# A change to a kernel

A Trainium2 kernel in raw Bass. Each change is traced through the code before it is run; then its result is given, and at the end why.

## The inputs

From the reference program:

~~~python
kernel_name = 'mk_flamingo_gated_d4_seqx_r4_29f625'
~~~

The reference program's inputs, by name, type and shape:

~~~text
x: float32 [16, 128, 256]
ctx_1024: float32 [16, 128, 256]
mask_Bx1xSxS2_ik1: int32 [16, 1, 128, 128]
g_xattn: float32 [4]
g_ffn: float32 [4]
L0_xattn_W_q: float32 [256, 256]
L0_xattn_b_q: float32 [256]
L0_xattn_W_k: float32 [256, 256]
L0_xattn_b_k: float32 [256]
L0_xattn_W_v: float32 [256, 256]
L0_xattn_b_v: float32 [256]
L0_xattn_W_o: float32 [256, 256]
L0_xattn_b_o: float32 [256]
L0_ffn_gate_w: float32 [16, 256]
L0_ffn_w1: float32 [16, 256, 128]
L0_ffn_w3: float32 [16, 256, 128]
L0_ffn_w2: float32 [16, 128, 256]
L1_xattn_W1: float32 [256, 256]
L1_xattn_b1: float32 [256]
L1_xattn_W2: float32 [256, 256]
L1_xattn_b2: float32 [256]
L1_xattn_gamma: float32 [256]
L1_xattn_beta: float32 [256]
L1_ffn_wqkv: float32 [2, 256, 1536]
L1_ffn_q_scale: float32 [2, 64]
L1_ffn_k_scale: float32 [2, 64]
L1_ffn_wo: float32 [2, 512, 256]
L1_ffn_ln_g: float32 [2, 256]
L1_ffn_ln_b: float32 [2, 256]
L1_ffn_w1: float32 [2, 256, 1364]
L1_ffn_b1: float32 [2, 1364]
L1_ffn_w2: float32 [2, 682, 256]
L1_ffn_b2: float32 [2, 256]
L2_xattn_W_kv: float32 [256, 512]
L2_xattn_W_q: float32 [256, 256]
L2_xattn_W_proj: float32 [256, 256]
L2_xattn_b_proj: float32 [256]
L2_ffn_gate_w: float32 [16, 256]
L2_ffn_w1: float32 [16, 256, 256]
L2_ffn_w2: float32 [16, 256, 256]
L2_ffn_shared_gu: float32 [512, 256]
L2_ffn_shared_down: float32 [256, 256]
L3_xattn_Wq: float32 [256, 256]
L3_xattn_bq: float32 [256]
L3_xattn_Wk: float32 [256, 256]
L3_xattn_bk: float32 [256]
L3_xattn_Wv: float32 [256, 256]
L3_xattn_bv: float32 [256]
L3_xattn_Wo: float32 [256, 256]
L3_xattn_bo: float32 [256]
L3_xattn_phase: float32 [16, 1, 1]
L3_ffn_w_freq_real: float32 [256, 256]
L3_ffn_w_freq_imag: float32 [256, 256]
L3_ffn_bias: float32 [256]
~~~

## The kernel

This version passes the check below. Parts that the changes do not touch are left out, as marked.

~~~python
from contextlib import ExitStack
import numpy as np
import concourse.bass as bass
from concourse import mybir
P = 128
NB, S, D = 16, 128, 256
KC = D // P
E, TOPK = 16, 4
GT = 512
NG = NB * S // GT
TPG = GT // P
H16, DH = 16, 16
LH, LD = 8, 64
INNER = LH * LD
# ... lines 15 to 22 left out
UNIT_GLU, UNIT_ONE = 3 * D, 2 * D
L0F = E * UNIT_GLU
UNITS1 = -(-HID // P)
WQKV, WO1 = KC * 3 * INNER, INNER // P * D
L1F = WQKV + WO1 + UNITS1 * UNIT_GLU
L2F = 2 * UNIT_GLU + 2 * E * UNIT_ONE
MLP1 = 2 * KC * D
ARENA = 2 * L1F + MLP1
MLP1_AT = 2 * L1F
assert L2F <= ARENA and L0F <= MLP1_AT
HEADS_W = 4 * KC * D
SLOT = HEADS_W + 6 + D
C_IDENT, C_PARITY, C_SHIFT, C_CAUSAL, C_ROPE = 0, P, 3 * P, 4 * P, 5 * P
C_BASE = C_ROPE + 4 * LD
# ... lines 37 to 39 left out
REGION = NB * S + P
TILES = (NB * S * TOPK + E * (P - 1)) // P
FULL = NB * S * TOPK // P
SPARE = TILES - FULL
# ... lines 44 to 46 left out
BATCHES = tuple((i, 2) for i in range(0, NB - 2, 2)) + ((NB - 2, 1), (NB - 1, 1))
# ... lines 48 to 50 left out
ROW = D + META
COLS1X, ROWS1X = 3 * KC, 3 * D
COLS1F, ROWS1F = 2 * KC + 2 * UNITS1, D + 2 * LD
# ... lines 54 to 56 left out
def run_pipeline(eng, pieces, count=NB):
    low, high = min(off for _, off in pieces), max(off for _, off in pieces)
# ... lines 59 to 69 left out
def at(fn, g):
    return lambda s: fn(s, g)
def after(eng, sem, value, s=None, first=0):
    if s is not None and isinstance(s.n, int) and s.n < first:
        return
    if isinstance(value, int) and value <= 0:
        return
    eng.wait_ge(sem, value)
def last(s):
    return isinstance(s.n, int) and s.n == NB - 1
def seq(t, s):
    if isinstance(s.n, int):
        return t[:, s.n, :]
    return t[:, bass.ds(s.n, 1), :].rearrange("p a d -> p (a d)")
class Phase:
# ... lines 85 to 87 left out
        self.ctx, self.work, self.signals = ExitStack(), ExitStack(), ExitStack()
    def __enter__(self):
        return self
    def sb(self, name, shape, dt=F32):
        return self.ctx.enter_context(self.nc.sbuf_tensor(f"{self.name}_{name}", shape, dt))
    def ps(self, name, shape, dt=F32):
        return self.ctx.enter_context(self.nc.psum_tensor(f"{self.name}_{name}", shape, dt))
    def sem(self, name):
        s = self.signals.enter_context(self.nc.semaphore(f"{self.name}_{name}"))
        self.sems.append(s)
        return s
    def semaphores(self, names):
        return [self.sem(n) for n in names.split()]
# ... lines 101 to 114 left out
class Core:
    def __init__(self, nc, ctx, dram):
        self.nc, self.dram = nc, dram
        def sb(name, shape, dt=F32):
            return ctx.enter_context(nc.sbuf_tensor(name, shape, dt))
        self.X = sb("X", [P, NB, D])
        self.slot = sb("slot", [P, SLOT])
        self.arena = sb("arena", [P, ARENA])
        self.consts = sb("consts", [P, CONSTS])
        self.gates = sb("gates", [P, 8])
        self.stats = sb("stats", [P, NB, 12])
        self.mean, self.rstd, self.var, self.tmp = (sb(n, [P, NB]) for n in ("mean", "rstd", "var", "tmp"))
# ... lines 127 to 129 left out
        self.half = sb("half", [P, 1])
        self.zero = sb("zero", [P, ROW])
        self.s_zero = ctx.enter_context(nc.semaphore("zeros_ready"))
        self.mv = sb("mv", [P, NB, 2])
        self.gatew = sb("gatew", [P, 2, KC, E])
        self.vec1x = sb("vec1x", [P, COLS1X + ROWS1X])
        self.vec1f = sb("vec1f", [P, 2, COLS1F + ROWS1F])
        self.ident = self.consts[:, C_IDENT:C_IDENT + P]
# ... lines 138 to 177 stand in the diff
        self.eng, self.sem, self.base, self.n = eng, sem, base, 0
    def __call__(self, ins, wait=True):
        ins.then_inc(self.sem, 1)
        self.n += 1
        if wait:
            self.eng.wait_ge(self.sem, self.base + self.n)
MAGIC = float(0x5F3759DF)
def guess_rsqrt(vec, y, v):
# ... lines 186 to 193 left out
def finish_stats(nc, link, c, groups, eps):
    v = nc.vector
    parts = c.stats[:, :, 0:3 * groups].rearrange("p b (g s) -> p b g s", s=3)
    means, m2 = parts[:, :, :, 1], parts[:, :, :, 2]
    dev, var, t = c.dev[:, :, 0:groups], c.var[:, :], c.tmp[:, :]
    link(v.tensor_reduce(c.mean[:, :], means, AXX, ALU.add))
    link(v.tensor_scalar(c.mean[:, :], c.mean[:, :], 1.0 / groups, None, ALU.mult))
    link(v.tensor_tensor(dev, means, c.mean[:, :].unsqueeze(2).broadcast_to([P, NB, groups]), ALU.subtract))
    link(v.tensor_tensor(dev, dev, dev, ALU.mult))
    link(v.tensor_reduce(t, dev, AXX, ALU.add))
    link(v.tensor_reduce(var, m2, AXX, ALU.add))
    link(v.tensor_scalar(var, var, 1.0 / D, eps, ALU.mult, ALU.add))
    link(v.scalar_tensor_tensor(var, t, 1.0 / groups, var, ALU.mult, ALU.add))
    rsqrt(v, link, c.rstd[:, :], var, t)
def normalize(nc, c, dst, src, s):
    return nc.vector.tensor_scalar(dst, src, per_seq(c.mean, s), per_seq(c.rstd, s), ALU.subtract, ALU.mult)
# ... lines 210 to 213 left out
class Route:
    def __init__(self, nc, ctx, sems, name, gate, which, unit, keep):
        self.name, self.gate, self.which, self.unit, self.keep = name, gate, which, unit, keep
        def sb(n, shape, dt=F32):
            return ctx.enter_context(nc.sbuf_tensor(f"{n}_{name}", shape, dt))
        self.hr = sb("hr", [P, RING, ROW])
        self.place = sb("place", [P, NB, TOPK], U32)
        self.carry = sb("carry", [P, 2, E])
        self.ends, self.table = sb("ends", [1, E], I32), sb("table", [1, 2 * P], I32)
        self.xT = sb("xT", [P, KC, (NB if keep else 2) * P])
        self.rows = nc.dram_tensor(f"rows_{name}", (E * REGION + SPARE * P, ROW), F32).ap()
        self.outs = nc.dram_tensor(f"outs_{name}", (TILES * P + NB * S * TOPK, D), F32).ap()
        def sem(n):
            return sems.enter_context(nc.semaphore(f"{n}_{name}"))
        self.s_sent = [sem(f"sent{i}") for i in range(RING)]
        self.s_out = [sem(f"out{i}") for i in range(YR)]
        self.s_empty, self.s_place = sem("emptied"), sem("place")
    def turned(self, n):
# ... lines 232 to 241 left out
def root(nc, pool, c, s, s_mv, s_root, eps):
# ... lines 243 to 251 left out
def fetch(sp, r, s, into, done):
    rows = r.outs[TILES * P + s.n * S * TOPK:TILES * P + (s.n + 1) * S * TOPK].rearrange("(t j) d -> t j d", j=TOPK)
    sp.dma_start(into, rows).then_inc(done, 16)
def gather_in(nc, pool, c, s, got, s_got, s_sum):
    pool.wait_ge(s_got, 16 * (s.n // 3) + 16)
    for j in range(TOPK):
        after(pool, s_sum, TOPK * s.n + j)
        nc.gpsimd.tensor_tensor(c.X[:, s.n, :], got[:, j], c.X[:, s.n, :], ALU.add).then_inc(s_sum, 1)
def each_round(pieces, first=-2, final=NB + 2):
    for t in range(first, final):
        for fn, off in pieces:
            if 0 <= t + off < NB:
                fn(Step(t + off, (t + off) % 2, (t + off) // 2))
def heads_attention(nc, c, name, gate, mask=None, loads=(), route=None, gathered=None):
    with Phase(nc, name) as ph:
        W = c.slot[:, 0:HEADS_W].rearrange("p (m k n) -> p m k n", m=4, k=KC)
        wq, wk, wv, wo = W[:, 0], W[:, 1], W[:, 2], W[:, 3]
        cols = c.slot[:, HEADS_W:HEADS_W + 6]
        bq, bk, bv, bo = cols[:, 0:2], cols[:, 2:4], cols[:, 4:6], c.slot[:, HEADS_W + 6:SLOT]
        hn = ph.sb("hn", [P, 2, D])
        hT, cT, qT, kc = (ph.sb(n, [P, 2, KC, P]) for n in ("hT", "cT", "qT", "kc"))
        kEO = ph.sb("kEO", [P, 2, KC, 2, P])
        vx = ph.sb("vx", [P, 2, H16, 32])
# ... lines 275 to 277 left out
        oS = ph.sb("oS", [P, 4, P])
        rs = ph.sb("rs", [P, H16])
        on, oT = ph.sb("on", [P, D]), ph.sb("oT", [P, KC, P])
        bvb = ph.sb("bvb", [P, KC, P])
        gbo = ph.sb("gbo", [P, D])
        bq4 = ph.sb("bq4", [P, KC])
        if mask is not None:
            spare = c.arena[:, L0F:MLP1_AT]
            mi = spare[:, 0:NB * P].bitcast(I32).rearrange("p (b k) -> p b k", b=NB)
            low = spare[:, NB * P:NB * P * 3 // 2].bitcast(BF16).rearrange("p (b k) -> p b k", b=NB)
        if route is not None:
# ... lines 289 to 291 left out
            sel = ph.sb("sel", [P, NB + len(BATCHES), E], BF16)
            slots = ph.sb("slots", [P, 2, E])
            count = ph.sb("count", [P, 2, 2, 8 + E])
            total = ph.sb("total", [P, 2])
        if gathered is not None:
            got = ph.sb("got", [P, 3, TOPK, D])
        psS = ph.ps("psS", [P, 4, 512])
        psP = ph.ps("psP", [P, 2, 512])
# ... lines 300 to 316 stand in the diff
            return q, first, size, slice(0, size)
# ... lines 318 to 330 stand in the diff
            if route is not None:
# ... lines 332 to 347 stand in the diff
                    ins = nc.gpsimd.tensor_tensor(kEO[:, s.p, :, eo], kc[:, s.p],
                                                  c.parity[:, eo, :].unsqueeze(1).broadcast_to([P, KC, P]), ALU.mult)
                ins.then_inc(s_k, 1)
            def output_bias(s):
                pool.wait_ge(s_ln, s.n + 1)
                nc.gpsimd.tensor_tensor(seq(c.X, s), seq(c.X, s), gbo[:, :], ALU.add).then_inc(s_xb, 1)
            def gather(s):
                gather_in(nc, pool, c, s, got[:, s.n % 3], s_got[s.n % 3], s_sum)
            def roots(s):
                root(nc, pool, c, s, s_mv, s_root, 1e-5)
# ... lines 358 to 380 stand in the diff
                                         low[:, s.n, :].unsqueeze(1).broadcast_to([P, 4, P]),
                                         start=True, stop=False, skip_group_check=True)
                for k in range(KC):
                    for g in range(4):
                        if k == 0 and mask is None:
                            after(pe, s_exp, s.n * 4 - 3 + g)
                        r = slice(32 * g, 32 * g + 32)
                        mm = nc.tensor.matmul(psS[:, g, k * 256:(k + 1) * 256], qT[r, s.p, k], kEO[r, s.p, k],
                                              start=(mask is None), stop=True, skip_group_check=True)
                        if k == KC - 1:
                            mm.then_inc(s_S, 1)
            def turn_in(s):
                pe.wait_ge(s_ln, s.n + 1)
# ... lines 394 to 398 left out
                mm.then_inc(s_T, 1)
# ... lines 400 to 405 left out
            def keys(s):
                pe.wait_ge(s_ctx[s.p], s.h * 16 + 16)
                pe.wait_ge(s_hT, s.n + 1)
                project(wk, cT, s, s_K)
            def queries(s):
                pe.wait_ge(s_kc, s.n + 1)
                project(wq, hT, s, s_Q)
            def values_in(s):
# ... lines 414 to 416 left out
                mm.then_inc(s_V, 1)
            def turn(s, g):
                pe.wait_ge(s_exp, s.n * 4 + g + 1)
                if g == 0:
                    pe.wait_ge(s_vx, min(s.n + 2, NB))
# ... lines 422 to 425 left out
                    if route is not None:
                        after(pe, s_lo, s.n - 2)
                if g > 1:
                    pe.wait_ge(s_pT1 if g % 2 else s_pT0, s.n * 2 + 1)
                for j in range(4):
                    mm = nc.tensor.transpose(psP[:, g % 2, j * P:(j + 1) * P], pr[:, s.p, g, j * P:(j + 1) * P], c.ident)
                mm.then_inc(s_pt, 1)
            def weigh(s, g):
# ... lines 434 to 439 stand in the diff
                mm.then_inc(s_pv, 1)
            def turn_back(s):
                pe.wait_ge(s_oS, s.n + 1)
                for g in range(4):
                    mm = nc.tensor.transpose(psB[:, g * P:(g + 1) * P], oS[:, g], c.ident)
                mm.then_inc(s_bk, 1)
            def turn_out(s):
# ... lines 447 to 458 left out
            def route_turn(s):
                pe.wait_ge(s_hr, s.n + 1)
                pe.wait_ge(s_vx, min(s.n + 5, NB))
# ... lines 462 to 473 left out
            def rank(s):
# ... lines 475 to 478 left out
                pe.wait_ge(s_q, min(s.n + 7, NB))
# ... lines 480 to 488 left out
            each_round([(scores, 0)] + [(logits, -4)] * (route is not None)
                       + [(at(turn, 0), -1), (at(turn, 1), -1), (turn_out, -2), (keys, 1),
                          (at(weigh, 0), -1), (at(weigh, 1), -1), (at(turn, 2), -1), (at(turn, 3), -1), (queries, 1),
                          (at(weigh, 2), -1), (at(weigh, 3), -1), (values_in, 1)]
                       + [(rank, -5)] * (route is not None) + [(output, -2), (turn_back, -1)]
                       + [(route_turn, -3)] * (route is not None) + [(turn_in, 2)], low_t, high_t)
        @block.scalar
# ... lines 496 to 502 stand in the diff
                for j in range(4):
                    ins = nc.scalar.activation(pr[:, s.p, g, j * P:(j + 1) * P], psS[:, g, j * P:(j + 1) * P], ACT.Exp,
                                               bias=nmx[:, s.p, 4 * g + j:4 * g + j + 1])
                ins.then_inc(s_exp, 1)
            def turned(s, g):
                act.wait_ge(s_pt, s.n * 4 + g + 1)
                after(act, s_pv, s.n * 4 - 3 + g)
                nc.scalar.activation(pT[:, g], psP[:, 1], ACT.Copy).then_inc(s_pT1, 1)
            def keys(s):
                act.wait_ge(s_K, s.n + 1)
                after(act, s_k, s.n - 1)
                for k in range(KC):
                    ins = nc.scalar.activation(kc[:, s.p, k], psA[:, k * P:(k + 1) * P], ACT.Identity, bias=bk[:, k:k + 1])
                ins.then_inc(s_kc, 1)
            def output(s):
                act.wait_ge(s_pv, s.n * 4 + 4)
                after(act, s_bk, s.n)
                nc.scalar.activation(oS[:, :, :].rearrange("p g q -> p (g q)"), psB[:, :], ACT.Copy).then_inc(s_oS, 1)
            def logits(s):
# ... lines 522 to 524 left out
                nc.scalar.activation(lg[:, q % 2, s.n - BATCHES[q][0]], psP[:, 1, 0:E], ACT.Copy).then_inc(s_lo, 1)
# ... lines 526 to 531 left out
            def route_rows(s):
                act.wait_ge(s_root, 3 * s.n + 3)
                after(act, r.s_sent[s.n % RING], 64 * (s.n // RING))
                nc.scalar.activation(r.hr[:, s.n % RING, 0:D], c.X[:, s.n, :], ACT.Identity, scale=c.rstd[:, s.n:s.n + 1],
                                     bias=c.tmp[:, s.n:s.n + 1]).then_inc(s_hr, 1)
            def values_in(s):
                act.wait_ge(s_V, s.n + 1)
                after(act, s_pv, s.n * 4 - 4)
                nc.scalar.activation(vx[:, s.p, :, 0:DH], psP[:, 0, 0:D].rearrange("p (h d) -> p h d", h=H16),
                                     ACT.Copy).then_inc(s_vx, 1)
            def route_in(s):
# ... lines 543 to 545 left out
                nc.scalar.activation(r.turned(s.n), psP[:, 0, 0:D].rearrange("p (k t) -> p k t", k=KC),
                                     ACT.Copy).then_inc(s_ri, 1)
            each_round([(logits, -4)] * (route is not None)
                       + [(at(turned, 1), -1), (at(exps, 0), 0), (keys, 1), (at(turned, 3), -1), (at(exps, 1), 0)]
                       + [(weights, -5), (route_rows, -3)] * (route is not None)
                       + [(values_in, 1), (output, -1), (at(exps, 2), 0), (at(exps, 3), 0)]
                       + [(route_in, -3)] * (route is not None), low_t, high_t)
        @block.vector
        def _(dve):
# ... lines 555 to 582 stand in the diff
                nc.vector.bn_stats(c.stats[:, s.n, 0:6], c.X[:, s.n, :]).then_inc(s_st, 1)
                moments(nc, dve, c, s, s_st, s_mv)
            def rows_in(s):
                dve.wait_ge(s_T, s.n + 1)
                after(dve, s_Q, s.n - 1)
                nc.vector.tensor_copy(hT[:, s.p].rearrange("p k t -> p (k t)"), psA[:, 0:D]).then_inc(s_hT, 1)
            def queries(s):
                dve.wait_ge(s_Q, s.n + 1)
                after(dve, s_S, s.n * 4 - 4)
                for k in range(KC):
                    ins = nc.vector.tensor_scalar(qT[:, s.p, k], psA[:, k * P:(k + 1) * P], DH ** -0.5, bq4[:, k:k + 1],
                                                  ALU.mult, ALU.add)
                ins.then_inc(s_q, 1)
            def tops(s, g):
                dve.wait_ge(s_S, s.n * 4 + g + 1)
                nc.vector.tensor_reduce(nmx[:, s.p, 4 * g:4 * g + 4], psS[:, g].rearrange("p (h k) -> p h k", h=4),
                                        AXX, ALU.max, negate=True).then_inc(s_mx, 1)
            def turned(s, g):
# ... lines 601 to 603 left out
            def divide(s):
                o = psB[:, :].rearrange("p (h e) -> p h e", h=H16)
                dve.wait_ge(s_bk, s.n + 1)
                nc.vector.reciprocal(rs[:, :], o[:, :, DH]).then_inc(s_rs, 1)
                dve.wait_ge(s_rs, s.n + 1)
                after(dve, s_ot, s.n)
                nc.vector.tensor_tensor(on[:, :].rearrange("p (h d) -> p h d", h=H16), o[:, :, 0:DH],
                                        rs[:, :].unsqueeze(2).broadcast_to([P, H16, DH]), ALU.mult).then_inc(s_on, 1)
            def turned_out(s):
                dve.wait_ge(s_ot, s.n + 1)
                after(dve, s_out, s.n)
                nc.vector.tensor_copy(oT[:, :, :].rearrange("p k t -> p (k t)"), psB[:, 0:D]).then_inc(s_oT, 1)
            def output(s):
# ... lines 617 to 621 left out
                ins = nc.vector.bn_stats(seq(c.stats, s)[:, 0:6], seq(c.X, s))
# ... lines 623 to 642 left out
            def shares(s):
# ... lines 644 to 664 left out
                nc.vector.scalar_tensor_tensor(r.hr[:, ring, D + E:ROW], n[:, 1, :, 8:], -1.0,
                                               c.consts[:, C_TOKEN + first:C_TOKEN + first + size].unsqueeze(2)
                                               .broadcast_to([P, size, E]), ALU.add, ALU.add).then_inc(r.s_place, 1)
            def put_down(s):
                if s.n not in LASTS:
                    return
                q, first, size, own = batch(s)
                h = q % 2
                dve.wait_ge(s_rank, q + 1)
                dve.wait_ge(s_sel, q + 1)
                ranks = psA[:, 256:256 + (size + 1) * E].rearrange("p (b e) -> p b e", e=E)
                nc.vector.tensor_tensor(slots[:, own], ranks[:, own], r.carry[:, h].unsqueeze(1).broadcast_to([P, size, E]), ALU.add)
                placed(nc.vector.tensor_tensor(r.carry[:, 1 - h], ranks[:, size], r.carry[:, h], ALU.add))
                picked(nc.vector.tensor_tensor(won[:, h, own], slots[:, own], sel[:, first + q:first + q + size], ALU.mult))
# ... lines 679 to 685 stand in the diff
                       + [(output_moments, -2), (pick, -4)] * (route is not None), low_t, high_t)
def tokens_in(nc, c, name, xT, src, affine=None, gate_w=None, scores_dram=None, shift=False, loads=()):
    with Phase(nc, name) as ph:
        hn = ph.sb("hn", [P, 2, D])
        psT = ph.ps("psT", [P, 2, 512])
        psL = ph.ps("psL", [P, 2, 512])
        psW = ph.ps("psW", [P, 4, 512])
        s_fin, s_sh, s_ln, s_T, s_in, s_lg, s_lgo, s_r, s_e, s_wT, s_wo, s_sc, s_hs = ph.semaphores(
            "fin shifted ln T in logits logits_out routing exp wT wT_out stored hs")
        routed = gate_w is not None
        if routed:
            hs = ph.sb("hs", [P, 2, KC, P])
            lg, sel, eq, run, run2 = (ph.sb(n, [P, NB, E]) for n in ("logits", "sel", "eq", "run", "run2"))
# ... lines 699 to 711 left out
        def _(pe):
            c.wait(pe, "const")
            if affine is not None:
                c.wait(pe, affine[2])
            if shift:
                second = c.stats[:, :, 6:12]
                nc.tensor.matmul(psL[:, 0, 0:NB * 6], c.shift, second, start=True, stop=True).then_inc(s_lg, 1)
                def shift_in(s):
                    if isinstance(s.n, int) and s.n < 2:
                        pe.wait_ge(s_sh, 1)
                    else:
                        pe.wait_ge(s_ln, s.n * 2 - 2)
                    nc.tensor.matmul(psL[:, s.p, 0:P], c.shift, seq(src, s)[:, P:D], start=True, stop=True).then_inc(s_lg, 1)
# ... lines 725 to 747 left out
        def _(act):
            c.wait(act, "const")
            def copy_in(s):
# ... lines 751 to 756 left out
                else:
                    for k in range(KC):
                        ins = nc.scalar.activation(xT[:, k, bass.ds(s.n * P, P)], psT[:, s.p, k * P:(k + 1) * P], ACT.Identity,
                                                   scale=affine[0][:, k:k + 1], bias=affine[1][:, k:k + 1])
# ... lines 761 to 793 left out
def units(nc, c, name, weights, xT, plan, func, gate, scores_dram=None, bias=None, row=None, state=None,
          into_x=True, loads=()):
# ... lines 796 to 921 left out
def single_attention(nc, c, Y, gate, r, loads=()):
    W = c.arena[:, MLP1_AT:MLP1_AT + MLP1].rearrange("p (m k n) -> p m k n", m=2, k=KC)
# ... lines 924 to 926 left out
        hn = ph.sb("hn", [P, 2, D])
        hT = ph.sb("hT", [P, 2, KC, P])
        pr, pT = ph.sb("pr", [P, 2, P]), ph.sb("pT", [P, 2, P])
        mx, sm, rs = ph.sb("mx", [P, 2]), ph.sb("sm", [P, 2]), ph.sb("rs", [P, 2])
        psT, psS, psP, psV = (ph.ps(n, [P, 2, 512]) for n in ("psT", "psS", "psP", "psV"))
        got = ph.sb("got", [P, 3, TOPK, D])
        s_ln, s_kept, s_T, s_hT, s_S, s_mx, s_sub, s_exp, s_pt, s_pT, s_v, s_rs, s_y = ph.semaphores(
            "ln kept T hT S mx sub exp pt pT v rs y")
        s_got = [ph.sem(f"got{i}") for i in range(3)]
        s_sum, s_st, s_mv, s_root = ph.semaphores("sum stats mv root")
# ... lines 937 to 939 left out
            def get(s):
                after(sp, s_sum, TOPK * (s.n - 2))
                fetch(sp, r, s, got[:, s.n % 3], s_got[s.n % 3])
# ... lines 943 to 1034 left out
        s_fin, s_bb, s_ln, s_g, s_xb, s_T, s_x1T, s_H, s_h1, s_o, s_y = ph.semaphores("fin bb ln g xb T x1T H h1 o y")
# ... lines 1036 to 1105 left out
        x2, x3 = ph.sb("x2", [P, 2, D]), ph.sb("x3", [P, 2, D])
        s_fin, s_ln, s_g, s_b, s_x = ph.semaphores("fin ln g b x")
# ... lines 1108 to 1131 left out
def window_attention(nc, c, Y, layer, loads=()):
# ... lines 1133 to 1135 left out
    wo = c.arena[:, base + WQKV:base + WQKV + WO1].rearrange("p (k n) -> p k n", k=INNER // P)
# ... lines 1137 to 1139 left out
        hn = ph.sb("hn", [P, 2, D])
        hT = ph.sb("hT", [P, 2, KC, P])
# ... lines 1142 to 1149 left out
        vx = ph.sb("vx", [P, 2, LH, LD + 1])
        pr = ph.sb("pr", [P, 2, 2, 512])
        mx = ph.sb("mx", [P, 2, 2, 4])
        pT = ph.sb("pT", [P, 2, 512])
        rs = ph.sb("rs", [P, 2, 4])
        on, oT = ph.sb("on", [P, INNER]), ph.sb("oT", [P, 4, P])
# ... lines 1156 to 1158 left out
        psB = ph.ps("psB", [P, 2, 512])
# ... lines 1160 to 1383 left out
def turn_by_phase(nc, c):
    W = c.slot[:, 0:HEADS_W].rearrange("p (m k n) -> p m k n", m=4, k=KC)
    with Phase(nc, "L3x_turn") as ph:
        ang = ph.sb("ang", [P, 8, H16])
        rows = ph.sb("rows", [P, 2, D])
        t = [ph.sb(f"t{i}", [P, KC, H16, DH // 2]) for i in range(2)]
        psT = ph.ps("psT", [P, 4, P])
        s_in, s_r, s_sin, s_T = ph.semaphores("in r sin T")
# ... lines 1392 to 1445 left out
def fourier_filter(nc, c, gate, out):
    with Phase(nc, "L3f") as ph:
        base = 3 * KC * D
        dft = c.arena[:, 0:base].rearrange("p (m k n) -> p m k n", m=3, k=KC)
        w = c.arena[:, base:base + 2 * KC * D].rearrange("p (m k n) -> p m k n", m=2, k=KC)
        bias = c.arena[:, base + 2 * KC * D:base + 2 * KC * D + D]
        aT = ph.sb("aT", [P, 2, KC, D])
        M = ph.sb("M", [P, KC, D])
        hn, hT = ph.sb("hn", [P, 2, D]), ph.sb("hT", [P, 2, KC, P])
        yo = ph.sb("yo", [P, 2, D])
        psA, psT, psY = ph.ps("psA", [P, 4, 512]), ph.ps("psT", [P, 2, 512]), ph.ps("psY", [P, 2, 512])
        s_fin, s_A, s_a, s_M, s_m, s_ln, s_T, s_hT, s_y, s_yo, s_x, s_out = ph.semaphores(
# ... lines 1458 to 1466 left out
        def _(pe):
# ... lines 1468 to 1487 left out
            def turn(s):
# ... lines 1489 to 1492 left out
                mm.then_inc(s_T, 1)
            def filtered(s):
                pe.wait_ge(s_hT, s.n + 1)
# ... lines 1496 to 1501 left out
        def _(act):
            act.wait_ge(s_A, 1)
            for i in range(4):
                nc.scalar.activation(aT[:, i // 2, i % 2], psA[:, i, 0:D], ACT.Copy, scale=1.0 / D).then_inc(s_a, 1)
            act.wait_ge(s_M, 1)
            for o in range(KC):
                nc.scalar.activation(M[:, o], psY[:, o, 0:D], ACT.Copy).then_inc(s_m, 1)
            def turned(s):
                act.wait_ge(s_T, s.n + 1)
                after(act, s_y, s.n - 1, s, 2)
                nc.scalar.activation(hT[:, s.p].rearrange("p k t -> p (k t)"), psT[:, s.p, 0:D], ACT.Copy).then_inc(s_hT, 1)
            run_pipeline(act, [(turned, 1)])
        @block.vector
        def _(dve):
            c.wait(dve, "L3f")
            finish_stats(nc, Chain(dve, s_fin), c, 2, 1e-5)
            def rows(s):
                after(dve, s_T, s.n - 1, s, 2)
                normalize(nc, c, hn[:, s.p], seq(c.X, s), s).then_inc(s_ln, 1)
            def add(s):
                dve.wait_ge(s_y, s.n + 1)
                after(dve, s_x, s.n - 1, s, 2)
                nc.vector.tensor_tensor(yo[:, s.p], psY[:, s.p, 0:D], bias, ALU.add).then_inc(s_yo, 1)
                dve.wait_ge(s_yo, s.n + 1)
                nc.vector.scalar_tensor_tensor(seq(c.X, s), yo[:, s.p], c.gates[:, gate:gate + 1], seq(c.X, s),
                                               ALU.mult, ALU.add).then_inc(s_x, 1)
            run_pipeline(dve, [(rows, 1), (add, -1)])
def prepare(nc, c, d):
    with Phase(nc, "start") as ph:
# ... lines 1531 to 1542 stand in the diff
            nc.scalar.activation(c.gates[:, :], c.gates[:, :], ACT.Tanh).then_inc(c.s_gate, 1)
# ... lines 1544 to 1551 stand in the diff
            nc.vector.memset(c.half[:, :], -0.5)
            nc.vector.memset(c.zero[:, :], 0.0).then_inc(c.s_zero, 1)
            nc.vector.tensor_copy(c.causal[:, :], c.consts[:, C_CAUSAL:C_CAUSAL + P].unsqueeze(1).broadcast_to([P, 4, P]))
def window_layers(nc, c, Y, gate):
    for layer in range(2):
        name = f"L1f{layer}"
        window_attention(nc, c, Y, layer)
        cols = c.vec1f[:, layer, 0:COLS1F]
        start = layer * L1F + WQKV + WO1
        with nc.sbuf_tensor(f"xT_{name}", [P, KC, NB * S], F32) as xT:
            tokens_in(nc, c, name + "_in", xT, Y, affine=(cols[:, 0:2], cols[:, 2:4], name), shift=True)
            units(nc, c, name + "_units", name, xT, [(start + u * UNIT_GLU, True, None) for u in range(UNITS1)], ACT.Gelu, gate,
                  bias=(cols[:, 4:4 + UNITS1], cols[:, 4 + UNITS1:]), row=c.vec1f[:, layer, COLS1F:COLS1F + D],
                  state=Y, into_x=(layer == 1))
TABLE_ROUTE = 4 + 8 + 12 + 3
def expert_tiles(nc, c, r, weights, glu, first, shared=False, loads=()):
    XR, W, G = 6, 2 * P, NB // 2
    GROUPS = G if shared else 0
    with Phase(nc, r.name + "_tiles") as ph:
# ... lines 1571 to 1578 left out
        s_ends, s_tab, s_turned, s_table, s_one = ph.semaphores("ends tab turned table one")
        s_hs, s_gs, s_as, s_ds, s_ys = ph.semaphores("hs gs as ds ys")
        s_T, s_xT, s_h, s_sg, s_act, s_ta, s_aT, s_d, s_y, s_own, s_pair, s_spot = ph.semaphores("T xT h sg act ta aT d y own pair spot")
        s_x = [ph.sem(f"x{i}") for i in range(XR)]
        parts = 1 if glu else 2
        block = ph.block()
        def empty(eng, experts):
            eng.wait_ge(s_ends, 1)
            for e in experts:
                row = nc.values_load(r.ends[0:1, e:e + 1], engines=[eng.engine], min_val=e * REGION, max_val=(e + 1) * REGION - P,
                                     skip_runtime_bounds_check_because="the end of an expert's rows lies in its region")
                eng.dma_start(r.rows[bass.ds(row, P)], c.zero[:, :]).then_inc(r.s_empty, 16)
        @block.sync
        def _(sp):
# ... lines 1593 to 1599 left out
            for t in range(TILES):
                after(sp, s_T, t - XR + 1)
                after(sp, s_own, t - XR + 1)
                row = nc.values_load(r.table[0:1, P + t:P + t + 1], engines=[sp.engine], min_val=0,
# ... lines 1604 to 1737 left out
        def _(dve):
# ... lines 1739 to 1788 left out
            def rows_in(t):
                dve.wait_ge(s_T, t + 1)
                after(dve, s_h, t - 1)
                nc.vector.tensor_copy(xT[:, t % 2], psT[:, t % 2, 0:D]).then_inc(s_xT, 1)
# ... lines 1793 to 1797 left out
            def owned(t):
# ... lines 1799 to 1801 left out
                nc.vector.tensor_tensor(own[:, t % 2], xs[:, t % XR, D:ROW].rearrange("p (i e) -> p i e", i=2),
                                        one[:, t, :].unsqueeze(1).broadcast_to([P, 2, E]), ALU.mult).then_inc(s_own, 1)
# ... lines 1804 to 1808 left out
            def spotted(t):
                dve.wait_ge(s_pair, t + 1)
                after(dve, r.s_out[t % YR], 16 * (t // YR))
                nc.vector.tensor_tensor(spot[:, t % YR:t % YR + 1], pair[:, t % YR, 1:2], c.consts[:, C_PAD + t:C_PAD + t + 1], ALU.max).then_inc(s_spot, 1)
# ... lines 1813 to 1823 left out
                    rows_in(t + 2)
                spotted(t)
def flamingo_stack(nc, dram, out):
    with ExitStack() as ctx:
        Phase.old = None
        c = Core(nc, ctx, dram)
        prepare(nc, c, dram)
        def loads(*names):
# ... lines 1832 to 1838 stand in the diff
                    single_attention(nc, c, Y, 2, r, loads("ctx", "L1f0", "L1f1"))
# ... lines 1840 to 1849 stand in the diff
    k = w.shape[0] // P
    return w.reshape(k, P, -1).transpose(1, 0, 2).reshape(P, -1)
def columns(v):
    return np.asarray(v).reshape(-1, P).T
def glu_unit(gate, up, down):
    m = P - gate.shape[1]
    return np.concatenate([chunks(np.pad(gate, ((0, 0), (0, m)))), chunks(np.pad(up, ((0, 0), (0, m)))),
                           np.pad(down, ((0, m), (0, 0)))], axis=1)
def glu_expert(gate, up, down):
    return np.concatenate([chunks(np.concatenate([gate, up], axis=1)), chunks(down)], axis=1)
def constants():
# ... lines 1861 to 1863 left out
    half = np.arange(0, LD, 2, dtype=np.float32)
# ... lines 1865 to 1868 left out
    scale = base[None, :] ** ((t - S // 2) / np.float32(64))[:, None]
# ... lines 1870 to 1878 left out
def layout(i):
    f = {k: np.asarray(v) for k, v in i.items()}
    zero = np.zeros(D, np.float32)
# ... lines 1882 to 1935 left out
    dram = {k: nc.dram_tensor(f"in_{k}", v.shape, mybir.dt.from_np(v.dtype), kind="ExternalInput").ap()
            for k, v in arrays.items()}
# ... lines 1938 to 1941 left out
~~~

## The check

Each version is built for the chip and then run in the instruction-level simulator with its race detector on. The run must end, and the outputs must be finite and agree with the reference within bounds. A version can fail by a data race, a semaphore race, a deadlock, NaN or inf, wrong values, a read of memory that it has not written, or a refusal by the build. The simulator fills memory that was never written with NaN and refuses most reads of bytes that still belong to an earlier tile. The race detector takes semaphore waits and drains, with what follows from them, as order. Queue order serves between TensorE's matmuls and transposes, except in the row-tile case below; on another engine it does not order a compute instruction's write after an earlier compute instruction's read, whatever the distance. It also counts as data races, when nothing orders them, two engines on one PSUM bank and 32-partition quadrant, reads included; two matmuls from different row tiles of one tiling mode into one bank and quadrant; and two Pool instructions in which different Q7 cores both read or both write the same 16 partitions, the cores being counted from each operand's start partition. A wait on an engine's compute instruction covers its earlier compute instructions. Most reads of SBUF or PSUM bytes last written under another tensor's name are refused, padding included.

## Change 1, to the kernel above

~~~diff
--- before.py
+++ after.py
@@ -138,40 +138,44 @@
         self.parity = self.consts[:, C_PARITY:C_SHIFT].rearrange("p (e t) -> p e t", e=2)
         self.shift = self.consts[:, C_SHIFT:C_SHIFT + P]
         self.rope = self.consts[:, C_ROPE:C_ROPE + 4 * LD]
-        names = ["const", "L0x", "L0f", "L1x", "L1f0", "L1f1", "L2x", "L2f", "L3x", "L3f", "ctx"]
+        names = ["const", "x0", "x1", "x2", "x3", "L0x", "L0f", "L1x", "L1f0", "L1f1", "L2x", "L2f", "L3x", "L3f", "ctx"]
         self.loaded = {n: ctx.enter_context(nc.semaphore(f"loaded_{n}")) for n in names}
         self.s_gate = ctx.enter_context(nc.semaphore("gates_ready"))
+    def parts(self, name):
+        d = self.dram
+        if name in ("L0x", "L2x", "L3x"):
+            return [(self.slot[:, 0:HEADS_W + 6], d[f"w_{name}"]),
+                    (self.slot[:, HEADS_W + 6:SLOT], d[f"row_{name}"].partition_broadcast(P))]
+        if name in ("L0f", "L2f"):
+            n = (L0F if name == "L0f" else L2F) // 8
+            return [(self.arena[:, a:a + n], d[f"w_{name}"][:, a:a + n]) for a in range(0, 8 * n, n)]
+        if name == "L1x":
+            return [(self.arena[:, MLP1_AT:MLP1_AT + MLP1], d["w_L1x"]), (self.vec1x[:, 0:COLS1X], d["col_L1x"]),
+                    (self.vec1x[:, COLS1X:], d["row_L1x"].partition_broadcast(P))]
+        if name == "ctx":
+            some = [slice(b, b + NB // 4) for b in range(0, NB, NB // 4)]
+            return [(self.ctxT[:, q], d["ctxT"][q].rearrange("b p k t -> p b k t")) for q in some] \
+                + [(self.ctx[:, q], d["ctx"][q].rearrange("b t d -> t b d")) for q in some]
+        if name == "L3f":
+            return [(self.arena[:, 0:3 * KC * D], d["dft"]), (self.arena[:, 3 * KC * D:5 * KC * D], d["w_L3f"]),
+                    (self.arena[:, 5 * KC * D:5 * KC * D + D], d["row_L3f"].partition_broadcast(P))]
+        i = int(name[-1])
+        return [(self.arena[:, i * L1F:(i + 1) * L1F], d[f"w_{name}"]), (self.vec1f[:, i, 0:COLS1F], d[f"col_{name}"]),
+                (self.vec1f[:, i, COLS1F:], d[f"row_{name}"].partition_broadcast(P))]
     def dma(self, eng, name, dst, src):
         eng.dma_start(dst, src).then_inc(self.loaded[name], 16)
     def load(self, eng, name):
-        d = self.dram
-        if name in ("L0x", "L2x", "L3x"):
-            self.dma(eng, name, self.slot[:, 0:HEADS_W + 6], d[f"w_{name}"])
-            self.dma(eng, name, self.slot[:, HEADS_W + 6:SLOT], d[f"row_{name}"].partition_broadcast(P))
-        elif name in ("L0f", "L2f"):
-            n = L0F if name == "L0f" else L2F
-            for a in range(0, n, n // 4):
-                self.dma(eng, name, self.arena[:, a:a + n // 4], d[f"w_{name}"][:, a:a + n // 4])
-        elif name == "L1x":
-            self.dma(eng, name, self.arena[:, MLP1_AT:MLP1_AT + MLP1], d["w_L1x"])
-            self.dma(eng, name, self.vec1x[:, 0:COLS1X], d["col_L1x"])
-            self.dma(eng, name, self.vec1x[:, COLS1X:], d["row_L1x"].partition_broadcast(P))
-        elif name == "ctx":
-            for b in range(0, NB, NB // 4):
-                some = slice(b, b + NB // 4)
-                self.dma(eng, name, self.ctxT[:, some], d["ctxT"][some].rearrange("b p k t -> p b k t"))
-                self.dma(eng, name, self.ctx[:, some], d["ctx"][some].rearrange("b t d -> t b d"))
-        elif name == "L3f":
-            self.dma(eng, name, self.arena[:, 0:3 * KC * D], d["dft"])
-            self.dma(eng, name, self.arena[:, 3 * KC * D:5 * KC * D], d["w_L3f"])
-            self.dma(eng, name, self.arena[:, 5 * KC * D:5 * KC * D + D], d["row_L3f"].partition_broadcast(P))
-        else:
-            i = int(name[-1])
-            self.dma(eng, name, self.arena[:, i * L1F:(i + 1) * L1F], d[f"w_{name}"])
-            self.dma(eng, name, self.vec1f[:, i, 0:COLS1F], d[f"col_{name}"])
-            self.dma(eng, name, self.vec1f[:, i, COLS1F:], d[f"row_{name}"].partition_broadcast(P))
+        for dst, src in self.parts(name):
+            self.dma(eng, name, dst, src)
+    def load_in_rounds(self, eng, names, n):
+        parts = [(name, dst, src) for name in names for dst, src in self.parts(name)]
+        for i, (name, dst, src) in enumerate(parts):
+            if i * NB // len(parts) == n:
+                self.dma(eng, name, dst, src)
+    def dma_wait(self, eng, name, n):
+        eng.wait_ge(self.loaded[name], 16 * n)
     def wait(self, eng, name):
-        n = {"L0x": 2, "L2x": 2, "L3x": 2, "L0f": 4, "L2f": 4, "const": 4, "ctx": 8}.get(name, 3)
+        n = {"L0x": 2, "L2x": 2, "L3x": 2, "L0f": 8, "L2f": 8, "ctx": 8}.get(name, 3)
         eng.wait_ge(self.loaded[name], 16 * n)
 class Chain:
     def __init__(self, eng, sem, base=0):
@@ -300,17 +304,18 @@
         psA = ph.ps("psA", [P, 512])
         psB = ph.ps("psB", [P, 512])
         s_ctx = [ph.sem("ctx0"), ph.sem("ctx1")]
-        (s_zero, s_fin, s_mi, s_low, s_b, s_bo, s_bias, s_ln, s_T, s_hT, s_K, s_kc, s_k, s_Q, s_q, s_V, s_vx, s_S,
+        (s_zero, s_low, s_b, s_bo, s_bias, s_ln, s_T, s_hT, s_K, s_kc, s_k, s_Q, s_q, s_V, s_vx, s_S,
          s_mx, s_exp, s_pt, s_pT0, s_pT1, s_pv, s_oS, s_bk, s_rs, s_on, s_ot, s_oT, s_out, s_xb, s_x) = ph.semaphores(
-            "zero fin mask low b bo bias ln T hT K kc k Q q V vx S mx exp pt pT0 pT1 pv oS bk rs on ot oT out xb x")
-        s_st, s_mv, s_root = ph.semaphores("stats mv root")
+            "zero low b bo bias ln T hT K kc k Q q V vx S mx exp pt pT0 pT1 pv oS bk rs on ot oT out xb x")
+        s_st, s_mv, s_root, s_rs0, s_mv0, s_root0 = ph.semaphores("stats mv root row_stats row_mv row_root")
+        s_mi = [ph.sem(f"mask{i}") for i in range(4 * (mask is not None))]
         if route is not None:
             s_hr, s_rt, s_ri, s_lg, s_lo, s_pick, s_sel, s_rank, s_put, s_ex, s_share = ph.semaphores(
                 "hr rt ri lg lo pick sel rank put ex share")
         if gathered is not None:
             s_got = [ph.sem(f"got{i}") for i in range(3)]
             s_sum = ph.sem("sum")
-        low_t, high_t = (-8 if gathered is not None else -2), (NB + 6 if route is not None else NB + 2)
+        low_t, high_t = (-8 if gathered is not None else -6), (NB + 6 if route is not None else NB + 2)
         def batch(s):
             q = LASTS.index(s.n)
             first, size = BATCHES[q]
@@ -318,13 +323,26 @@
         block = ph.block()
         @block.sync
         def _(sp):
-            if mask is not None:
-                sp.dma_start(mi[:, :, :], mask.rearrange("b q k -> q b k")).then_inc(s_mi, 16)
-            for load in loads:
-                load(sp)
+            def mask_in(s):
+                if s.n % 4 == 0:
+                    q = slice(s.n, s.n + 4)
+                    sp.dma_start(mi[:, q, :], mask[q].rearrange("b q k -> q b k")).then_inc(s_mi[s.n // 4], 16)
+            def rows_in(s):
+                if s.n % 4 == 0 and s.n > 0:
+                    q = slice(s.n, s.n + 4)
+                    c.dma(sp, f"x{s.n // 4}", c.X[:, q], c.dram["x"][q].rearrange("b p d -> p b d"))
+            def weights_in(s):
+                c.load_in_rounds(sp, loads, s.n)
+            def spare_rows(s):
+                if s.n < SPARE:
+                    row = E * REGION + s.n * P
+                    sp.dma_start(r.rows[row:row + P], c.zero[:, :]).then_inc(r.s_empty, 16)
             def context_in(s):
                 after(sp, s_V, s.n - 1)
                 sp.dma_start(cT[:, s.p], c.dram["ctxT"][s.n]).then_inc(s_ctx[s.p], 16)
+            def get(s):
+                after(sp, s_sum, TOPK * (s.n - 2))
+                fetch(sp, gathered, s, got[:, s.n % 3], s_got[s.n % 3])
             def get(s):
                 after(sp, s_sum, TOPK * (s.n - 2))
                 fetch(sp, gathered, s, got[:, s.n % 3], s_got[s.n % 3])
@@ -332,16 +350,28 @@
                 sp.wait_ge(c.s_zero, 1)
                 for i in range(SPARE):
                     sp.dma_start(r.rows[E * REGION + i * P:E * REGION + (i + 1) * P], c.zero[:, :]).then_inc(r.s_empty, 16)
-            each_round([(context_in, 1)] + [(get, 7)] * (gathered is not None), low_t, high_t)
+            if route is not None:
+                sp.wait_ge(c.s_zero, 1)
+            each_round([(mask_in, 6), (rows_in, 10)] * (mask is not None) + [(context_in, 2)] + [(get, 8)] * (gathered is not None)
+                       + [(weights_in, 0)] + [(spare_rows, 0)] * (route is not None), low_t, high_t)
         @block.gpsimd
         def _(pool):
             nc.gpsimd.memset(vx[:, :, :, :], 0.0).then_inc(s_zero, 1)
             pool.wait_ge(s_zero, 1)
             nc.gpsimd.memset(vx[:, :, :, DH:DH + 1], 1.0).then_inc(s_zero, 1)
-            pool.wait_ge(c.s_gate, 1)
-            pool.wait_ge(s_b, 4)
-            nc.gpsimd.tensor_scalar(gbo[:, :], gbo[:, :], c.gates[:, gate:gate + 1], None, ALU.mult).then_inc(s_bias, 1)
-            pool.wait_ge(s_bias, 1)
+            def row_roots(s):
+                if s.n % 4 == 0:
+                    q = slice(s.n, s.n + 4)
+                    pool.wait_ge(s_mv0, s.n // 4 + 1)
+                    nc.gpsimd.tensor_scalar(c.var[:, q], c.mv[:, q, 1], 1e-5, None, ALU.add).then_inc(s_root0, 1)
+                    pool.wait_ge(s_root0, s.n // 2 + 1)
+                    nc.gpsimd.tensor_tensor(c.rstd[:, q], c.var[:, q], c.half[:, :].broadcast_to([P, 4]), ALU.pow).then_inc(s_root0, 1)
+            def bias_row(s):
+                if s.n == 0:
+                    pool.wait_ge(c.s_gate, 1)
+                    pool.wait_ge(s_b, 4)
+                    nc.gpsimd.tensor_scalar(gbo[:, :], gbo[:, :], c.gates[:, gate:gate + 1], None, ALU.mult).then_inc(s_bias, 1)
+                    pool.wait_ge(s_bias, 1)
             def keys(s):
                 pool.wait_ge(s_kc, s.n + 1)
                 for eo in range(2):
@@ -358,23 +388,21 @@
             def sends(s):
                 if s.n < NB - 2:
                     send(nc, pool, r, s.n)
-            each_round([(gather, 5), (roots, 3)] * (gathered is not None)
-                       + [(output_bias, 0), (keys, 1)] + [(roots, -2), (sends, -6)] * (route is not None), low_t, high_t)
+            each_round([(gather, 5), (roots, 3)] * (gathered is not None) + [(row_roots, 4)] * (gathered is None)
+                       + [(bias_row, 0), (output_bias, 0), (keys, 1)] + [(roots, -2), (sends, -6)] * (route is not None), low_t, high_t)
         @block.tensor
         def _(pe):
             c.wait(pe, name)
             c.wait(pe, "const")
             pe.wait_ge(s_b, 2)
             for k in range(KC):
-                mm = nc.tensor.matmul(psA[:, 0:D], bvb[:, k], wo[:, k], start=(k == 0), stop=(k == KC - 1))
+                mm = nc.tensor.matmul(psB[:, 0:D], bvb[:, k], wo[:, k], start=(k == 0), stop=(k == KC - 1))
             mm.then_inc(s_bo, 1)
-            pe.wait_ge(s_b, 4)
-            if mask is not None:
-                pe.wait_ge(s_low, 1)
             def scores(s):
                 pe.wait_ge(s_k, s.n + 1)
                 pe.wait_ge(s_q, s.n + 1)
                 if mask is not None:
+                    pe.wait_ge(s_low, s.n // 4 + 1)
                     for g in range(4):
                         after(pe, s_exp, s.n * 4 - 3 + g)
                         nc.tensor.matmul(psS[:, g].rearrange("p (h k) -> p h k", h=4), c.ident16[:, :],
@@ -434,6 +462,8 @@
                 pe.wait_ge(s_pT1 if g % 2 else s_pT0, s.n * 2 + g // 2 + 1)
                 if g == 0:
                     after(pe, s_oT, s.n)
+                if g == 0 and s.n == 0:
+                    pe.wait_ge(s_b, 4)
                 for j in range(4):
                     mm = nc.tensor.matmul(psB[32 * j:32 * j + 32, g * P:(g + 1) * P], vx[:, s.p, 4 * g + j],
                                           pT[:, g, j * P:(j + 1) * P], start=True, stop=True, skip_group_check=True)
@@ -496,7 +526,9 @@
         def _(act):
             c.wait(act, name)
             c.wait(act, "const")
-            nc.scalar.activation(bq4[:, :], bq, ACT.Copy, scale=DH ** -0.5).then_inc(s_b, 1)
+            for k in range(KC):
+                nc.scalar.activation(bvb[:, k], c.ident, ACT.Identity, scale=0.0, bias=bv[:, k:k + 1])
+            nc.scalar.activation(bq4[:, :], bq, ACT.Copy, scale=DH ** -0.5).then_inc(s_b, 2)
             def exps(s, g):
                 act.wait_ge(s_mx, s.n * 4 + g + 1)
                 after(act, s_pt, s.n * 4 - 7 + g)
@@ -555,28 +587,40 @@
             c.wait(dve, name)
             c.wait(dve, "const")
             dve.wait_ge(c.s_gate, 1)
-            for k in range(KC):
-                ins = nc.vector.tensor_copy(bvb[:, k], bv[:, k:k + 1].broadcast_to([P, P]))
-            ins.then_inc(s_b, 1)
-            if gathered is None:
-                finish_stats(nc, Chain(dve, s_fin), c, 2, 1e-5)
-            if route is not None:
-                nc.vector.memset(sel[:, :, :], 0.0)
-                nc.vector.memset(count[:, :, :, :], 0.0)
-                nc.vector.tensor_copy(r.carry[:, 0], c.consts[:, C_BASE:C_BASE + E])
-            if mask is not None:
-                dve.wait_ge(s_mi, 16)
-                nc.vector.tensor_scalar(low[:, :, :], mi[:, :, :], 0.0, -1e30, ALU.is_equal, ALU.mult).then_inc(s_low, 1)
-            dve.wait_ge(s_bo, 1)
-            nc.vector.tensor_tensor(gbo[:, :], psA[:, 0:D], bo, ALU.add).then_inc(s_b, 2)
-            dve.wait_ge(s_b, 4)
-            dve.wait_ge(s_zero, 2)
+            def row_stats(s):
+                if s.n % 4:
+                    return
+                q = range(s.n, s.n + 4)
+                if mask is not None:
+                    c.dma_wait(dve, f"x{s.n // 4}", 1)
+                    for n in q:
+                        ins = nc.vector.bn_stats(c.stats[:, n, 0:6], c.X[:, n, :])
+                    ins.then_inc(s_rs0, 1)
+                    dve.wait_ge(s_rs0, s.n // 4 + 1)
+                for n in q:
+                    ins = nc.vector.bn_aggr(c.mv[:, n, :], c.stats[:, n, 0:6])
+                ins.then_inc(s_mv0, 1)
+            def lows(s):
+                if s.n % 4 == 0:
+                    q = slice(s.n, s.n + 4)
+                    dve.wait_ge(s_mi[s.n // 4], 16)
+                    nc.vector.tensor_scalar(low[:, q, :], mi[:, q, :], 0.0, -1e30, ALU.is_equal, ALU.mult).then_inc(s_low, 1)
+            def bias_row(s):
+                if s.n:
+                    return
+                dve.wait_ge(s_bo, 1)
+                nc.vector.tensor_tensor(gbo[:, :], psB[:, 0:D], bo, ALU.add).then_inc(s_b, 2)
+                dve.wait_ge(s_zero, 2)
+                if route is not None:
+                    nc.vector.memset(sel[:, :, :], 0.0)
+                    nc.vector.memset(count[:, :, :, :], 0.0)
+                    nc.vector.tensor_copy(r.carry[:, 0], c.consts[:, C_BASE:C_BASE + E])
             def rows(s):
                 after(dve, s_T, s.n - 1)
                 if gathered is None:
-                    normalize(nc, c, hn[:, s.p], seq(c.X, s), s).then_inc(s_ln, 1)
-                    return
-                dve.wait_ge(s_root, 3 * s.n + 2)
+                    dve.wait_ge(s_root0, 2 * (s.n // 4) + 2)
+                else:
+                    dve.wait_ge(s_root, 3 * s.n + 2)
                 centered(nc, c, hn[:, s.p], seq(c.X, s), s).then_inc(s_ln, 1)
             def gather(s):
                 dve.wait_ge(s_sum, TOPK * s.n + TOPK)
@@ -679,7 +723,8 @@
                 for i in range(size):
                     picked(nc.vector.max(put[:, h, i], won[:, h, i]), wait=(i == size - 1))
                 nc.vector.tensor_scalar(r.place[:, first:first + size], put[:, h, own, 0:TOPK], -1.0, None, ALU.add)
-            each_round([(gather, 4)] * (gathered is not None) + [(at(tops, 0), 0), (at(turned, 0), -1), (turned_out, -2),
+            each_round([(gather, 4)] * (gathered is not None) + [(row_stats, 4)] * (gathered is None)
+                       + [(lows, 3)] * (mask is not None) + [(bias_row, 0), (at(tops, 0), 0), (at(turned, 0), -1), (turned_out, -2),
                         (at(tops, 1), 0), (rows, 2), (at(tops, 2), 0), (at(turned, 2), -1), (at(tops, 3), 0), (queries, 1)]
                        + [(put_down, -5)] * (route is not None) + [(output, -2), (divide, -1)]
                        + [(shares, -5)] * (route is not None) + [(rows_in, 2)]
@@ -1531,12 +1576,11 @@
         block = ph.block()
         @block.sync
         def _(sp):
+            c.dma(sp, "x0", c.X[:, 0:4], d["x"][0:4].rearrange("b p d -> p b d"))
             c.dma(sp, "const", c.consts[:, :], d["consts"])
             c.dma(sp, "const", c.gates[:, :], d["gates"].partition_broadcast(P))
             c.dma(sp, "const", c.gatew[:, :].rearrange("p l k e -> p (l k e)"), d["gatew"])
-            c.dma(sp, "const", c.X[:, :, :], d["x"].rearrange("b p d -> p b d"))
-            for n in ("L0x", "L0f", "L1x"):
-                c.load(sp, n)
+            c.load(sp, "L0x")
         @block.scalar
         def _(act):
             c.wait(act, "const")
@@ -1544,8 +1588,6 @@
         @block.vector
         def _(dve):
             c.wait(dve, "const")
-            for b in range(NB):
-                nc.vector.bn_stats(c.stats[:, b, 0:6], c.X[:, b, :])
             nc.vector.tensor_copy(c.ident16[:, :], c.ident)
             nc.vector.tensor_scalar(c.before16[:, :], c.consts[:, C_CAUSAL:C_CAUSAL + P], 0.0, None, ALU.is_lt)
             nc.vector.memset(c.ones16[:, :], 1.0)
@@ -1832,7 +1874,7 @@
             return [lambda sp, n=n: c.load(sp, n) for n in names]
         with ExitStack() as first:
             r = Route(nc, first, ctx, "L0f", 1, 0, UNIT_GLU, False)
-            heads_attention(nc, c, "L0x", 0, mask=dram["mask"], route=r)
+            heads_attention(nc, c, "L0x", 0, mask=dram["mask"], loads=("L0f", "L1x"), route=r)
             expert_tiles(nc, c, r, "L0f", True, 0, loads=loads("L2x"))
             with nc.sbuf_tensor("Y", [P, NB, D], F32) as Y:
                 with nc.sbuf_tensor("ctxT", [P, NB, KC, P], F32) as c.ctxT, nc.sbuf_tensor("ctx", [P, NB, D], F32) as c.ctx:
@@ -1840,10 +1882,10 @@
                 window_layers(nc, c, Y, 3)
         with ExitStack() as second:
             r = Route(nc, second, ctx, "L2f", 5, 1, 2 * UNIT_ONE, True)
-            heads_attention(nc, c, "L2x", 4, loads=loads("L2f"), route=r)
+            heads_attention(nc, c, "L2x", 4, loads=("L2f",), route=r)
             expert_tiles(nc, c, r, "L2f", False, 2 * UNIT_GLU, shared=True, loads=loads("L3x"))
         turn_by_phase(nc, c)
-        heads_attention(nc, c, "L3x", 6, loads=loads("L3f"), gathered=r)
+        heads_attention(nc, c, "L3x", 6, loads=("L3f",), gathered=r)
         fourier_filter(nc, c, 7, out)
 def chunks(w):
     w = np.asarray(w)
~~~

### Trace

1. Hunks in order.
- Core: semaphores x0..x3 are added. `parts` lists the (dst, src) pairs, and L0f/L2f become 8 pieces. `load_in_rounds` and `dma_wait` are new; `wait` gives "const" 3.
- heads semaphores: s_fin goes, s_mi becomes a list of 4, row_stats/row_mv/row_root are added, and low_t goes from -2 to -6.
- SP: the mask, X, weights and spare-row DMAs are spread over rounds, and a second `get` appears.
- Pool: `row_roots` and `bias_row` move into rounds.
- PE: the bias matmul goes to psB, and the waits on s_b 4 and s_low move.
- ACT: builds bvb and increments s_b by 2.
- DVE: `row_stats`, `lows` and `bias_row` are added, and `rows` uses `centered`.
- prepare: loads x0, three const pieces and L0x; its bn_stats go.
- Callers pass tuples of names.

2. Counts. const has 3 DMAs (consts, gates, gatew), and `wait` defaults to 3. L0F = 16*768 = 12288, /8 = 1536. L2F = 1536 + 16384 = 17920, /8 = 2240, so range(0, 8n, n) gives exactly 8 pieces, matching 8. ctx gives 4+4 = 8, and L1x, L3f and L1f give 3 each. For ("L0f","L1x") there are 11 parts; i*16//11 runs 0,1,2,4,5,7,8,10,11,13,14, all within 0..15, so each part is issued once. For 3 parts the rounds are 0, 5, 10. The counts agree.

3. X arrival. `rows_in` has offset 10 and starts at t=-6 with s.n=4; then 8 at t=-2 and 12 at t=2. Block 0 is x0 in prepare. `row_stats` offset 4 reaches s.n=0,4,8,12 at t=-4,0,4,8, each behind `c.dma_wait(dve, f"x{s.n // 4}", 1)`. Pool writes X(n) in `output_bias` only after s_ln n+1, so behind that wait too. Every X block is loaded before use.

4. Row moments. bn_stats increments s_rs0, DVE waits s.n//4+1, bn_aggr increments s_mv0, and Pool waits s.n//4+1. The first Pool op makes s_root0 = 2k+1, and `s.n // 2 + 1` is 1,3,5,7 for s.n=0,4,8,12. The pow makes 2k+2, and `rows` waits `2 * (s.n // 4) + 2`. For n=0 `rows` is at t=-2 and Pool's part at t=-4; for n=4 they are t=2 and t=0. There is no cycle. c.half is Pool's SBUF operand, broadcast to [P,4], legal in shape and set in prepare. The body of `centered` is left out.

5. Mask. mask_in offset 6 sends s.n=0,4,8,12 at t=-6,-2,2,6; `lows` offset 3 handles them at t=-3,1,5,9, each on its own semaphore. `scores(s)` waits s_low s.n//4+1; scores(4) is at t=4, lows(4) at t=1. mi and low lie in arena[L0F:MLP1_AT], while L0f ends at L0F and L1x starts at MLP1_AT, so the weights loaded during these rounds stay clear.

6. Bias row. Does the s_b threshold of 2 have one meaning? ACT adds 2 on bq4, after the bvb copies. PE waits 2, writes psB and increments s_bo; DVE waits s_bo and only then adds 2. PE's first `weigh` (t=1) waits s_b 4 before touching psB, and ACT's and DVE's psB reads come after s_pv or s_bk. Reading ident with scale 0.0 gives 0*finite + bv, with ident loaded by const. bq4 reaches DVE's `queries` through s_Q, which follows PE's s_b wait. The bank is ordered.

7. Removing PE's early `s_b` 4 also removed the route from DVE's s_zero 2 wait to the first `values_in`. Can ACT write vx(0) at t=-1 while Pool's memsets run? Pool issues both memsets before `row_roots(0)`; `rows(0)` waits on s_root0 2, and a wait on that Pool instruction covers the earlier ones. Then s_ln, s_T, s_hT, s_K and s_V lead to ACT. With `gathered`, s_root does the same job. The vx writes are ordered.

8. SP block, read as the resulting text rather than as separate hunks. The duplicate `get` merely redefines the same function. Next, `if route is not None:` with its body survives as context:
`sp.wait_ge(c.s_zero, 1)`
`for i in range(SPARE):`
`sp.dma_start(r.rows[E * REGION + i * P:E * REGION + (i + 1) * P], c.zero[:, :]).then_inc(r.s_empty, 16)`.
No minus sign stands before it. After it comes `if route is not None: sp.wait_ge(c.s_zero, 1)` and each_round, whose list includes `[(spare_rows, 0)] * (route is not None)`.
Is this the same memory? TILES = (8192 + 2032)//128 = 79, FULL = 64, SPARE = 15. The loop writes rows E*REGION + i*128 for i = 0..14. `spare_rows` writes `row = E * REGION + s.n * P` for s.n = 0..14: identical DRAM ranges, each written twice.

9. Does anything order the pairs? First trip: the loop's i=0 DMA is issued at SP's start, the second at t=0. In between SP waits on s_V through context_in. s_V comes from PE and depends on the cT, X and weight DMAs, none of them an r.s_empty DMA. Middle trip, i=7 against t=7: the same. Last, i=14 against t=14: the same. Nothing printed in this phase waits on r.s_empty. The Trainium skill's DMA page states that two DMAs through the same queue are not ordered and that only the completion semaphore gives order. So the second write of each range does not wait for the first's own completion, although both store zeros.

10. Semaphore effect. r.s_empty now takes 30 increments of 16 from this phase, rather than 15, before `empty` adds E more. Its consumer's wait is left out; one counted for 15 + 16 DMAs could be met early by the wrong ones. That would also be a semaphore race, but only in expert_tiles, a phase later. It cannot hang, since there are only extra counts.

11. Rounds and deadlock. context_in offset 2 at round t waits s_V t+1, produced in PE round t-1. get offset 8 at round t waits for gather(t+5), which is in Pool round t and needs the DMA issued in SP round t-3. No cycle is seen. sel, count and carry are set at t=0, and `pick` starts at t=4.

12. Weighing. The duplicated spare-row zeroing is certain on every schedule and met in the first heads_attention at round 0, before the s_empty wait could misfire. Values would probably remain right, since both writes are zeros. The forecast is a data race on the DRAM rows of `rows_L0f`; the semaphore race is second.

Verdict before the run: it fails with a data race (chance of passing: 4 in 100).

### Result

The version failed with a semaphore race.

~~~text
SemaphoreRace: SP (I-4201) waits for semaphore $129 emptied_L0f >= 496, which can be met by SP (I-165) (incremented it to 464), SP (I-167) (incremented it to 480), Activation (I-8024) (incremented it to 496) and also by SP (I-4181) (incremented it to 704), Activation (I-8080) (incremented it to 720), SP (I-4189) (incremented it to 736): on hardware the wait may pass after either.
~~~

## Trying a fix

Step 10 found it, from the duplicate in step 8: SPARE + E = 31 increments give the 496 that SP (I-4201) awaits on emptied_L0f, but 46 arrive (736). The spare rows account for 480, so one Activation increment (I-8024) can meet it. Only `spare_rows` should remain.

~~~diff
--- before.py
+++ after.py
@@ -344,11 +344,4 @@
                 after(sp, s_sum, TOPK * (s.n - 2))
                 fetch(sp, gathered, s, got[:, s.n % 3], s_got[s.n % 3])
-            def get(s):
-                after(sp, s_sum, TOPK * (s.n - 2))
-                fetch(sp, gathered, s, got[:, s.n % 3], s_got[s.n % 3])
-            if route is not None:
-                sp.wait_ge(c.s_zero, 1)
-                for i in range(SPARE):
-                    sp.dma_start(r.rows[E * REGION + i * P:E * REGION + (i + 1) * P], c.zero[:, :]).then_inc(r.s_empty, 16)
             if route is not None:
                 sp.wait_ge(c.s_zero, 1)
~~~

With the old loop gone, each spare block is written once and `emptied` ends at 16 * (15 + 16) = 496, so the wait needs every increment; the L2f route is mended alike. The wait on `c.s_zero` still precedes the rounds, and dropping the doubled `get` changes nothing. The remaining risk is a fault that the first one hid in the rearranged statistics, mask or bias row; steps 4 to 7 found those ordered. Chance of passing: 90 in 100.

The patched version passed the check.

The run confirms that dropping the surviving loop cures the semaphore race and that the check finds no second fault behind it; it was not run on a chip. It adds no order and gives up no part of the change, since `spare_rows` stays in the rounds for both routes. The doubled `get` went in the same edit, so the run does not test the two removals apart.

## Why change 1 failed

The check requires that an increment which a wait does not count is ordered after the wait or after the increments that it counts; otherwise it can satisfy the wait in their place. Before the change the spare rows were zeroed by one loop only, so the awaited count was the full total and stood for every transfer.

A chip would be exposed too: the DMA page of the Trainium skill makes the full completion count the proof that data has landed. SP could likely read `r.rows` tiles before their padding is zeroed.

The trace in hindsight. Step 12 went wrong. It put the double write of spare rows ahead because it is "met in the first heads_attention at round 0", assuming without support that this pair would be the report. The message names only the semaphore; it reports no data race on the two zero writes. Step 9 is right that nothing printed in this phase waits on `r.s_empty`, and the patched version no longer has the double writes.

Step 10 held the real cause but stopped at a conditional: "one counted for 15 + 16 DMAs could be met early". It did not add the counts: 30 spare increments leave one clear sufficing where sixteen are meant. Step 12's "Values would probably remain right" considered only identical zeros and dropped this early release, which is the harmful part. The wait line is left out, which limited certainty, but the excess count was printed.

Step 7 reached a sound conclusion from a wrong premise. In the old code DVE raised `s_b` to 4 before `dve.wait_ge(s_zero, 2)`, so PE's `s_b` wait did not carry that order. It came from `rows` standing after the `s_zero` wait on DVE, and it was lost when that wait moved into `bias_row` at t=0, behind `rows(0)` at t=-2.

To carry over. When DMA increments move into a round loop, check that the old issuing loop is gone, and compare the semaphore's new total with the total its consumer needs. A surplus ordered neither after the wait nor after the increments that it counts lets the wait pass with some of the awaited transfers still in flight, even when the duplicated writes store the same values.
